# A change to a kernel

A Trainium2 kernel in raw Bass. Each change is traced through the code before it is run; then its result is given, and at the end why.

## The inputs

From the reference program:

~~~python
kernel_name = 'mk_lm_tower_d1_tok_ids512_r4_702f9e'
~~~

The reference program's inputs, by name, type and shape:

~~~text
x: int32 [4, 512]
fside_BS_event_times: float32 [4, 512]
mask_BS_i1_0: int32 [4, 512]
L0_tok_type_emb: float32 [32, 128]
L0_tok_Wq: float32 [4, 4, 128, 128]
L0_tok_bq: float32 [4, 4, 128]
L0_tok_Wk: float32 [4, 4, 128, 128]
L0_tok_bk: float32 [4, 4, 128]
L0_tok_Wv: float32 [4, 4, 128, 128]
L0_tok_bv: float32 [4, 4, 128]
L0_tok_Wo: float32 [4, 4, 128, 128]
L0_tok_bo: float32 [4, 4, 128]
L0_tok_ln_scale: float32 [4, 4, 128]
L0_tok_ln_bias: float32 [4, 4, 128]
L0_tok_final_scale: float32 [128]
L0_tok_final_bias: float32 [128]
L0_ffn_switch_w: float32 [16, 128]
L0_ffn_switch_b: float32 [16]
L0_ffn_expert_w: float32 [16, 128, 128]
L0_ffn_expert_b: float32 [16, 128]
~~~

## The kernel

This version passes the check below. Parts that the changes do not touch are left out, as marked.

~~~python
from contextlib import ExitStack
import numpy as np
import concourse.bass as bass
from concourse import mybir
F32 = mybir.dt.float32
F32R = mybir.dt.float32r
BF16 = mybir.dt.bfloat16
I32 = mybir.dt.int32
U32 = mybir.dt.uint32
ALU = mybir.AluOpType
ACT = mybir.ActivationFunctionType
AX = mybir.AxisListType
P = 128
B, S = 4, 512
NC = S // P
NT = B * NC
H, L, V, E = 4, 4, 32, 16
NG = H * L
NU = NG * B
CAP = int(1.2 * B * S / E)
EPS = 1e-5
NEG = -1e9
SCALE = 1.0 / np.sqrt(P)
BIG = 1.5 * 2.0 ** 23
TWO_PI = 2.0 * np.pi
PI1 = 6.28125
PI2 = float(np.float32(np.round((TWO_PI - PI1) * 2 ** 20) / 2 ** 20))
PI3 = float(TWO_PI - PI1 - PI2)
PI_MAX = 3.1415925
NORMS = [(0, "heads"), (0, "y"), (1, "heads"), (1, "y"), (2, "heads"), (2, "y"), (3, "heads"), (0, "x3"),
         (3, "y"), (1, "x3"), (2, "x3"), (3, "x3")]
TURNS = [(0, "y"), (1, "y"), (2, "y"), (0, "x3"), (3, "y"), (1, "x3"), (2, "x3"), (3, "x3")]
ROW_BQ, ROW_BK, ROW_BV, ROW_LNB, ROW_LNS, ROW_EB, ROW_SW, ROW_END = 0, 16, 32, 48, 64, 80, 96, 112
C_ID, C_IOTA, C_DIV, C_FOLD, C_TRI, C_END = 0, 128, 145, 209, 337, 465
def shape_constants():
    c = np.zeros((P, C_END), np.float32)
    c[:, C_ID:C_ID + P] = np.eye(P)
    fold = np.eye(P)
    fold[0, 1:] = -1.0
    fold[:, 0] = 0.0
    c[:, C_FOLD:C_FOLD + P] = fold
    c[:, C_TRI:C_TRI + P] = np.triu(np.ones((P, P)))
    rate = (2.0 * np.arange(P // 2)).astype(np.float32) * np.float32(-np.log(10000.0) / P)
    c[:, C_DIV:C_DIV + P // 2] = np.exp(rate)
    c[:, C_IOTA:C_IOTA + E] = np.arange(E)
    c[:, C_IOTA + E] = np.arange(P)
    return c
def tower(nc, ids, times, mask, type_emb, Wq, bq, Wk, bk, Wv, bv, Wo, bo, ln_scale, ln_bias,
          final_scale, final_bias, switch_w, switch_b, expert_w, expert_b, const, out):
    with ExitStack() as ctx:
        def sb(name, shape, dt=F32):
            return ctx.enter_context(nc.sbuf_tensor(name, shape, dt))
        def sem(name):
            return ctx.enter_context(nc.semaphore(name))
        bank = [ctx.enter_context(nc.psum_tensor(f"bank{i}", [P, 512], F32)) for i in range(8)]
        SC = bank[0:2]
        SA = bank[2:4]
        TB = bank[4]
        XB = bank[5]
        OB = [t[:, 0:258].rearrange("p (c d) -> p c d", c=2) for t in bank[6:8]]
        EMB = [bank[i] for i in (1, 2, 3, 7)]
        LOGIT = TB[:, 0:NC * E].rearrange("p (c e) -> p c e", e=E)
        CUM = TB[:, 0:NC * E].rearrange("p (c e) -> p c e", e=E)
        K = sb("K", [P, C_END])
        ident = K[:, C_ID:C_ID + P]
        negident = sb("negident", [P, P], BF16)
        tri = sb("tri", [P, P], BF16)
        ones = sb("ones", [P, P], BF16)
        rows = sb("rows", [ROW_END, P])
        time_rows = sb("time_rows", [NT, P])
        mask_rows = sb("mask_rows", [NT, P])
        time_cols = sb("time_cols", [P, NT])
        mask_cols = sb("mask_cols", [P, NT])
        cols = sb("cols", [P, ROW_END])
        mask_i = sb("mask_i", [NT, P], I32)
        mask_b = sb("mask_b", [P, B * S], I32)
        key_mask = sb("key_mask", [P, B, S])
        masked_all = sb("masked_all", [P, B])
        some_key = sb("some_key", [P, B])
        key_bias = sb("key_bias", [P, NT])
        fin_s = sb("fin_s", [P, P])
        fin_b = sb("fin_b", [P, P])
        sw_b = sb("sw_b", [P, 1])
        half = sb("half", [P, NC])
        eps_in = sb("eps_in", [P, NC])
        eps_sum = sb("eps_sum", [P, NC])
        ids_b = sb("ids_b", [V, B * S], I32)
# ... lines 88 to 91 left out
        X = sb("X", [P, H, B, S])
        w_raw = sb("w_raw", [P, 4, P])
        bo_row = sb("bo_row", [1, P])
        fold_t = sb("fold_t", [P, P])
        lncol = sb("lncol", [P, 2])
        bias3 = sb("bias3", [P, 3])
        w_til = sb("w_til", [P, 3, P])
        g_hi = sb("g_hi", [P, P], F32R)
        g_lo = sb("g_lo", [P, P], F32R)
        wvo = sb("wvo", [P, P])
        stats = sb("stats", [P, NC, 6])
        mv = [sb(f"mv{i}", [P, NC, 2]) for i in range(2)]
# ... lines 104 to 145 left out
        onehot_ready, emb_ready, angle_ready, wave_ready = map(sem, "onehot_ready emb_ready angle_ready wave_ready".split())
        x_ready, key_mask_ready, some_ready, mask_ready, setup = map(
            sem, "x_ready key_mask_ready some_ready mask_ready setup".split())
        x_copied = [sem(f"x_copied{b}") for b in range(B)]
        lncol_ready, fold_ready, w1_ready, w1_copied = map(sem, "lncol_ready fold_ready w1_ready w1_copied".split())
        bias3_ready, w_til_ready, w2_ready, w2_copied, w_ready = map(
            sem, "bias3_ready w_til_ready w2_ready w2_copied w_ready".split())
        stats_ready, mv_ready, veps_ready, rstd_ready, z_ready = map(
            sem, "stats_ready mv_ready veps_ready rstd_ready z_ready".split())
# ... lines 155 to 169 left out
        def unit(g, j, ahead):
            gg, b = g + (j + ahead) // B, (j + ahead) % B
            if isinstance(gg, int) and not 0 <= gg < NG:
                return None
            return gg, b, gg * B + b
        def next_pair(g):
            return None if isinstance(g, int) and g + 1 >= NG else g + 1
        def last_pair(g):
            return isinstance(g, int) and g == NG - 1
        def at_least(eng, s, n):
            if not isinstance(n, int) or n > 0:
                eng.wait_ge(s, n)
        def apart(eng, s, n):
            at_least(eng, s, n)
            if not isinstance(n, int):
                eng.sem_inc(passed, 1)
        def run_steps(step):
            def run(eng):
                for g in (-1, 0):
                    for j in range(B):
                        step(g, j)
                with eng.Fori(1, NG - 1) as g:
                    for j in range(B):
                        step(g, j)
                for j in range(B):
                    step(NG - 1, j)
                step(NG, 0)
            return run
        block = ctx.enter_context(nc.Block())
        @block.sync
        def _(sp):
# ... lines 201 to 208 left out
            def step(g, j):
                gw = next_pair(g)
                if j == 0 and gw is not None:
                    at_least(sp, w_ready, gw)
                    i = (gw % H) * L + gw // H
                    for k, w in enumerate((Wq, Wk, Wv, Wo)):
                        v = w.rearrange("h l a b -> (h l) a b")
                        sp.dma_start(w_raw[:, k, :], v[bass.ds(i, 1), :, :].rearrange("o a b -> a (o b)")).then_inc(ld_w, 16)
                    sp.dma_start(bo_row[:, :], bo.rearrange("h l d -> (h l) d")[bass.ds(i, 1), :]).then_inc(ld_w, 16)
                if isinstance(g, int) and g == -1 and j == 0:
                    sp.dma_start(ew[:, :, :], expert_w.rearrange("e f d -> f e d")).then_inc(ld_tail, 16)
                    sp.dma_start(fin_s[:, :], final_scale.unsqueeze(0).to_broadcast([P, P])).then_inc(ld_tail, 16)
                    sp.dma_start(fin_b[:, :], final_bias.unsqueeze(0).to_broadcast([P, P])).then_inc(ld_tail, 16)
                if isinstance(g, int) and (g, j) in ((-1, 1), (-1, 2), (-1, 3), (0, 0)):
                    b = g * B + j + 3
                    sp.wait_ge(x_ready, b + 1)
                    sp.dma_start(X[:, 1:H, b, :], X[:, 0:1, b, :].to_broadcast([P, H - 1, S])).then_inc(x_copied[b], 16)
            run_steps(step)(sp)
            for j in range(NT):
                sp.wait_ge(acc_ready, j + 1)
                sp.dma_start(out.rearrange("b (c p) d -> (b c) p d", p=P)[j], acc_out[j % 2][:, :]).then_inc(stored[j % 2], 16)
            for s in stored:
                sp.wait_ge(s, 16 * NT // 2)
        @block.tensor
        def _(pe):
            pe.wait_ge(ld_times, 32)
            pe.wait_ge(ld_const, 16)
            pe.transpose(bank[0][:, 0:NT], time_rows[:, :], K[0:NT, C_ID:C_ID + NT])
            pe.wait_ge(mask_rows_ready, 1)
            pe.transpose(bank[0][:, NT:2 * NT], mask_rows[:, :], K[0:NT, C_ID:C_ID + NT]).then_inc(times_turned, 1)
            pe.wait_ge(rows_ready, 1)
            pe.transpose(TB[:, 0:ROW_END], rows[:, :], K[0:ROW_END, C_ID:C_ID + ROW_END]).then_inc(cols_turned, 1)
            pe.wait_ge(onehot_ready, 1)
            for b in range(B):
                for c in range(NC):
                    mm = pe.matmul(EMB[b][:, c * P:(c + 1) * P],
                                   onehot[:, (b * NC + c) * P:(b * NC + c + 1) * P], emb[:, :],
                                   start=True, stop=True)
                mm.then_inc(emb_ready, 1)
            def scores(u, kc):
                g, b, n = u
                at_least(pe, exp_done, NC * n + kc - 1)
                if kc == 0:
                    at_least(pe, tl_ready, n + 1)
                    if isinstance(g, int) and n == 0:
                        pe.wait_ge(x_ready, B)
                ks = slice(kc * P, (kc + 1) * P)
                o = SC[kc % 2][:, :]
                pe.matmul(o, zh[b][:, ks], th[b % 2][:, :], start=True, stop=False)
                pe.matmul(o, zh[b][:, ks], tl[b % 2][:, :], start=False, stop=False)
                pe.matmul(o, zl[b][:, ks], th[b % 2][:, :], start=False, stop=True).then_inc(sc_ready, 1)
            def times_values(u, kc):
                g, b, n = u
                at_least(pe, exp_done, NC * n + kc + 1)
                if kc == 0:
                    at_least(pe, x_updated, n)
                for c in range(NC):
                    mm = pe.matmul(OB[c // 2][:, c % 2, :], prob[kc][:, c * P:(c + 1) * P],
                                   val[b][:, kc, :], start=(kc == 0 and c % 2 == 0), stop=(kc == NC - 1),
                                   skip_group_check=True)
                mm.then_inc(av_done, 1)
            def rough_scores(u, c):
                g, b, n = u
                if c == 0:
                    at_least(pe, th_ready, n + 1)
                    if isinstance(g, int) and n == 0:
                        pe.wait_ge(x_ready, 3)
                at_least(pe, max_ready, NC * n + c - 1)
                pe.matmul(SA[c % 2][:, :], th[b % 2][:, c * P:(c + 1) * P], zh[b][:, :],
                          start=True, stop=True).then_inc(sa_ready, 1)
            def turn_z(u):
                g, b, n = u
                at_least(pe, z_ready, n + 1)
                at_least(pe, v_copied, n)
                for c in range(NC):
                    mm = pe.transpose(XB[:, c * P:(c + 1) * P], z[b % 2][:, c, :], ident)
                mm.then_inc(zt_ready, 1)
            def values(u):
                g, b, n = u
                at_least(pe, zt_copied, n + 1)
                at_least(pe, w_ready, g + 1)
                for c in range(NC):
                    mm = pe.matmul(XB[:, c * P:(c + 1) * P], zT[b][:, c * P:(c + 1) * P], wvo[:, :],
                                   start=True, stop=True)
                mm.then_inc(v_ready, 1)
            def project(u):
                g, b, n = u
                at_least(pe, zlo_ready, n + 1)
                at_least(pe, tl_ready, n)
                pe.matmul(TB[:, :], g_hi[:, :], zh[b][:, :], start=True, stop=False)
                pe.matmul(TB[:, :], g_hi[:, :], zl[b][:, :], start=False, stop=False)
                pe.matmul(TB[:, :], g_lo[:, :], zh[b][:, :], start=False, stop=True).then_inc(t_ready, 1)
            def inject(u):
                g, b, n = u
                at_least(pe, max_ready, NC * (n + 1))
                for c in range(NC):
                    mm = pe.matmul(TB[0:1, c * P:(c + 1) * P], mcol[:, c:c + 1], negident[:, :],
                                   start=False, stop=True, skip_group_check=True)
                mm.then_inc(inj_ready, 1)
            def fold_1(gw, n2):
                at_least(pe, fold_ready, gw + 1)
                at_least(pe, ld_w, 80 * (gw + 1))
                if n2:
                    at_least(pe, zt_copied, n2[2] + 1)
                for k in range(3):
                    mm = pe.matmul(XB[:, k * P:(k + 1) * P], w_raw[:, k, :], fold_t[:, :], start=True, stop=True)
                mm.then_inc(w1_ready, 1)
            def fold_2(gw):
                at_least(pe, w_til_ready, gw + 1)
                at_least(pe, v_copied, gw * B - 1)
                pe.matmul(XB[:, 0:P], w_til[:, 0, :], w_til[:, 1, :], start=True, stop=True)
                pe.matmul(XB[:, P:2 * P], w_til[:, 2, :], w_raw[:, 3, :], start=True, stop=True).then_inc(w2_ready, 1)
            def turn_experts(q):
                pe.wait_ge(ew_folded, 4)
                if q:
                    pe.wait_ge(ew_ready, q)
                for k in range(4):
                    mm = pe.transpose(XB[:, k * P:(k + 1) * P], ew[:, 4 * q + k, :], ident)
                mm.then_inc(ew_turned, 1)
            def step(g, j):
                last, now, nxt, nxt2 = (unit(g, j, a) for a in (-1, 0, 1, 2))
                gw = next_pair(g)
                if now: scores(now, 0)
                if j == 2 and gw is not None: fold_2(gw)
                if last: times_values(last, 2)
                if nxt: rough_scores(nxt, 0)
                if j == 2 and gw is not None:
                    at_least(pe, w_ready, gw + 1)
                if last_pair(g) and j >= 2: turn_experts(2 * j - 4)
                if nxt2: turn_z(nxt2)
                if nxt: rough_scores(nxt, 1)
                if last: times_values(last, 3)
                if now: scores(now, 1)
                if nxt: rough_scores(nxt, 2)
                if j == 1 and gw is not None:
                    at_least(pe, v_copied, gw * B - 1)
                    fold_1(gw, nxt2)
                if nxt: rough_scores(nxt, 3)
                if now: scores(now, 2)
                if nxt2:
                    if j == 1 and gw is not None:
                        at_least(pe, w1_copied, g + 2)
                    values(nxt2)
                if last_pair(g) and j >= 2: turn_experts(2 * j - 3)
                if nxt: inject(nxt)
                if now: times_values(now, 0)
                if now: scores(now, 3)
                if now: times_values(now, 1)
                if nxt2: project(nxt2)
            run_steps(step)(pe)
            def turn_rows(b, what):
                i = TURNS.index((b, what))
                if i == 0:
                    pe.wait_ge(ew_ready, 4)
                pe.wait_ge(*((y_ready, b + 1) if what == "y" else (x3_ready, b + 1)))
                if i:
                    pe.wait_ge(turned_copied, i)
                for c in range(NC):
                    mm = pe.transpose(XB[:, c * P:(c + 1) * P], val[b][:, c, 0:P] if what == "y" else x3[:, b * NC + c, :], ident)
                mm.then_inc(turned, 1)
            def tail_values(b, kc):
                pe.wait_ge(tail_exp, NC * b + kc + 1)
                if kc == 0:
                    pe.wait_ge(*((h1_ready, b) if b else (x_updated, NU)))
                for c in range(NC):
                    mm = pe.matmul(OB[c // 2][:, c % 2, :], prob[kc][:, c * P:(c + 1) * P], val[b][:, kc, :],
                                   start=(kc == 0 and c % 2 == 0), stop=(kc == NC - 1), skip_group_check=True)
                mm.then_inc(tail_av, 1)
            def tail_scores(b, kc):
                if kc == 0:
                    pe.wait_ge(turned_copied, TURNS.index((b, "y")) + 1)
                if NC * b + kc >= 2:
                    pe.wait_ge(tail_exp, NC * b + kc - 1)
                pe.matmul(SC[kc % 2][:, :], ones[:, :], square[:, b, :, :], start=True, stop=False)
                pe.matmul(SC[kc % 2][:, :], zT[b][:, kc * P:(kc + 1) * P], zT[b][:, :],
                          start=False, stop=True).then_inc(tail_sc, 1)
            def attend(b):
                tail_scores(b, 0)
                tail_scores(b, 1)
                if b == 2: logits(0)
                tail_values(b, 0)
                tail_scores(b, 2)
                tail_values(b, 1)
                tail_scores(b, 3)
                if b < B - 1: turn_rows(b + 1, "y")
                if b == 3: logits(1)
                tail_values(b, 2)
                tail_values(b, 3)
            def logits(b):
                pe.wait_ge(turned_copied, TURNS.index((b, "x3")) + 1)
                if b:
                    pe.wait_ge(group_ready, b)
                for c in range(NC):
                    mm = pe.matmul(LOGIT[:, c, :], zT[b][:, c * P:(c + 1) * P], cols[:, ROW_SW:ROW_SW + E],
                                   start=True, stop=True)
                mm.then_inc(logit_ready, 1)
            def count_routes(b):
                pe.wait_ge(routed, b + 1)
                pe.matmul(CUM, tri[:, :], route1[:, b * NC:(b + 1) * NC, :], start=True, stop=True)
                for i in range((b + 1) * NC - 1):
                    c = max(i + 1 - b * NC, 0)
                    mm = pe.matmul(CUM[:, c:NC, :], ones[:, :], route1[:, i:i + 1, :].to_broadcast([P, NC - c, E]),
                                   start=False, stop=True, skip_group_check=True)
                mm.then_inc(cum_ready, 1)
            def turn_groups(j):
                if j < NT:
                    pe.wait_ge(xg_ready, j + 1)
                    if j >= 2:
                        pe.wait_ge(grouped_ready, j - 1)
                    for a in range(4):
                        mm = pe.transpose(SA[j % 2][:, a * P:(a + 1) * P], xg[j % 2][:, a, :], ident)
                    mm.then_inc(grouped, 1)
# ... lines 421 to 453 left out
        @block.scalar
        def _(act):
            act.dma_start(K[:, :], const).then_inc(ld_const, 16)
            act.dma_start(ids_b[:, :], ids.rearrange("b s -> (b s)").unsqueeze(0).to_broadcast([V, B * S])).then_inc(ld_ids, 16)
            act.dma_start(emb[:, :], type_emb).then_inc(ld_ids, 16)
            act.wait_ge(times_turned, 1)
            act.copy(time_cols[:, :], bank[0][:, 0:NT])
            act.copy(mask_cols[:, :], bank[0][:, NT:2 * NT]).then_inc(times_ready, 1)
            act.wait_ge(cols_turned, 1)
            act.copy(cols[:, 0:ROW_EB].rearrange("p (k l h) -> p k h l", l=L, h=H),
                     TB[:, 0:ROW_EB].rearrange("p (k h l) -> p k h l", l=L, h=H))
            act.copy(cols[:, ROW_EB:ROW_END], TB[:, ROW_EB:ROW_END]).then_inc(cols_ready, 1)
            def waves(b):
                act.wait_ge(angle_ready, b // 2 + 1)
                w = wave[:, b, :].rearrange("p (c i a) -> p c i a", c=NC, a=2)
                act.activation(w[:, :, :, 0], angle[:, b * NC:(b + 1) * NC, :], ACT.Sin)
                act.activation(w[:, :, :, 1], turns[:, b * NC:(b + 1) * NC, :], ACT.Sin, scale=-1.0, bias=half_pi[:, 0:1]).then_inc(wave_ready, 1)
            def exps(u, kc):
                g, b, n = u
                at_least(act, sc_ready, NC * n + kc + 1)
                at_least(act, av_done, NC * (n - 1) + kc + 1)
                act.activation(prob[kc][:, :], SC[kc % 2][:, :], ACT.Exp,
                               bias=key_bias[:, b * NC + kc:b * NC + kc + 1]).then_inc(exp_done, 1)
            def step(g, j):
                now, nxt, nxt2 = (unit(g, j, a) for a in (0, 1, 2))
                gw = next_pair(g)
                if isinstance(g, int) and g == -1 and j in (0, 2):
                    waves(j)
                    waves(j + 1)
                if isinstance(g, int) and (g, j) == (0, 0):
                    act.wait_ge(mask_ready, 1)
                if now: exps(now, 0)
                if j == 2 and gw is not None:
                    at_least(act, w2_ready, gw + 1)
                    act.activation(g_hi[:, :], XB[:, 0:P], ACT.Identity, scale=float(SCALE)).then_inc(w2_copied, 1)
                    act.copy(wvo[:, :], XB[:, P:2 * P]).then_inc(w2_copied, 1)
                if last_pair(g) and j >= 2: experts_high(2 * j - 4)
                if nxt2:
                    at_least(act, zt_ready, nxt2[2] + 1)
                    act.copy(zh[nxt2[1]][:, :], XB[:, :]).then_inc(zhi_ready, 1)
                    act.copy(zT[nxt2[1]][:, :], XB[:, :]).then_inc(zt_copied, 1)
                if now: exps(now, 1)
                if j == 1 and gw is not None:
                    at_least(act, w1_ready, gw + 1)
                    act.copy(w_til[:, :, :], XB[:, 0:3 * P].rearrange("p (k d) -> p k d", k=3)).then_inc(w1_copied, 1)
                if now: exps(now, 2)
                if last_pair(g) and j >= 2: experts_high(2 * j - 3)
                if nxt2:
                    at_least(act, v_ready, nxt2[2] + 1)
                    act.copy(val[nxt2[1]][:, :, 0:P], XB[:, :].rearrange("p (c d) -> p c d", c=NC)).then_inc(v_copied, 1)
                if nxt:
                    at_least(act, inj_ready, nxt[2] + 1)
                    act.activation(th[nxt[1] % 2][0:1, :], TB[0:1, :], ACT.Identity,
                                   scale=some_key[0:1, nxt[1]:nxt[1] + 1]).then_inc(row_ready, 1)
                if now: exps(now, 3)
                if nxt2:
                    if isinstance(g, int) and nxt2[2] == 0:
                        act.wait_ge(some_ready, 1)
                    at_least(act, t_ready, nxt2[2] + 1)
                    act.activation(th[nxt2[1] % 2][:, :], TB[:, :], ACT.Identity,
                                   scale=some_key[:, nxt2[1]:nxt2[1] + 1]).then_inc(th_ready, 1)
            def experts_high(q):
                act.wait_ge(ew_turned, q + 1)
                act.copy(eh[:, 4 * q:4 * q + 4, :], XB[:, :].rearrange("p (k d) -> p k d", k=4)).then_inc(ew_high, 1)
            run_steps(step)(act)
            def turned_copy(b, i):
                act.wait_ge(turned, i + 1)
                act.copy(zT[b][:, :], XB[:, :]).then_inc(turned_copied, 1)
            def attention_exps(b):
                for kc in range(NC):
                    act.wait_ge(tail_sc, NC * b + kc + 1)
                    if b:
                        act.wait_ge(tail_av, NC * (b - 1) + kc + 1)
                    act.activation(prob[kc][:, :], SC[kc % 2][:, :], ACT.Exp).then_inc(tail_exp, 1)
                    if kc == 2 and b < B - 1:
                        turned_copy(b + 1, TURNS.index((b + 1, "y")))
            def route_exps(b):
                js = slice(b * NC, (b + 1) * NC)
                act.wait_ge(lshift_ready, b + 1)
                act.activation(lexp[:, js, :], lexp[:, js, :], ACT.Exp).then_inc(lexp_ready, 1)
            def group_rows(j):
                if j < NT:
                    act.wait_ge(group_ready, j // NC + 1)
                    for a in range(4):
                        ins = act.activation(xg[j % 2][:, a, :], x3[:, j, :], ACT.Identity, scale=group[:, j, a:a + 1])
                    ins.then_inc(xg_ready, 1)
# ... lines 540 to 561 left out
        def _(dve):
            count = [0]
            def then(ins):
                count[0] += 1
                ins.then_inc(chain, 1)
                dve.wait_ge(chain, count[0])
            for t in z + [x3]:
                dve.memset(t[:, :, 0:1], 1.0)
            for t in val:
                dve.memset(t[:, :, P:P + 1], 1.0)
            dve.memset(half_pi[:, :], float(np.pi / 2))
            dve.memset(half[:, :], -0.5)
            dve.memset(eps_in[:, :], EPS)
            dve.memset(eps_sum[:, :], H * H * EPS)
            dve.memset(ones[:, :], 1.0)
            dve.wait_ge(ld_times, 32)
            dve.tensor_scalar(mask_rows[:, :], mask_i[:, :], 0, NEG, ALU.is_equal, ALU.mult).then_inc(mask_rows_ready, 1)
            dve.wait_ge(ld_rows, 16 * 8)
            sw_rows = rows[ROW_SW:ROW_SW + E, :]
            then(dve.tensor_scalar(sw_rows[:, 1:P], sw_rows[:, 1:P], sw_rows[:, 0:1], None, ALU.subtract))
            dve.tensor_copy(sw_rows[:, 0:1], sw_b[ROW_SW:ROW_SW + E, :]).then_inc(rows_ready, 1)
            dve.wait_ge(ld_const, 16)
            dve.wait_ge(ld_ids, 32)
            dve.tensor_scalar(onehot[:, :], ids_b[:, :], K[0:V, C_IOTA + E:C_IOTA + E + 1], None,
                              ALU.is_equal).then_inc(onehot_ready, 1)
            dve.tensor_copy(tri[:, :], K[:, C_TRI:C_TRI + P])
            dve.tensor_scalar(negident[:, :], ident, -1.0, None, ALU.mult).then_inc(setup, 1)
            def encode(b):
                js = slice(b * NC, (b + 2) * NC)
                n = 2 * NC
                a, k = angle[:, js, :], turns[:, js, :]
                then(dve.tensor_tensor(a, time_cols[:, js].unsqueeze(2).to_broadcast([P, n, P // 2]),
                                       K[:, C_DIV:C_DIV + P // 2].unsqueeze(1).to_broadcast([P, n, P // 2]), ALU.mult))
                then(dve.tensor_scalar(k, a, float(1.0 / TWO_PI), BIG, ALU.mult, ALU.add))
                then(dve.tensor_scalar(k, k, BIG, None, ALU.subtract))
                for part in (PI1, PI2, PI3):
                    then(dve.scalar_tensor_tensor(out=a, in0=k, scalar=-part, in1=a, op0=ALU.mult, op1=ALU.add))
                then(dve.tensor_scalar(a, a, PI_MAX, -PI_MAX, ALU.min, ALU.max))
                dve.scalar_tensor_tensor(out=k, in0=a, scalar=-1.0, in1=a, op0=ALU.mult, op1=ALU.max).then_inc(angle_ready, 1)
            def masks():
                dve.wait_ge(key_mask_ready, 1)
                then(dve.tensor_reduce(masked_all[:, :], key_mask[:, :, :], AX.X, ALU.max))
                dve.tensor_scalar(some_key[:, :], masked_all[:, :], 0.0, None, ALU.is_equal).then_inc(some_ready, 1)
                dve.wait_ge(some_ready, 1)
                for b in range(B):
                    dve.tensor_scalar(key_mask[:, b, :], key_mask[:, b, :], some_key[:, b:b + 1], None, ALU.mult)
                dve.tensor_tensor(key_bias[:, :].rearrange("p (b c) -> p b c", b=B),
                                  mask_cols[:, :].rearrange("p (b c) -> p b c", b=B),
                                  some_key[:, :].unsqueeze(2).to_broadcast([P, B, NC]), ALU.mult).then_inc(mask_ready, 1)
            dve.wait_ge(times_ready, 1)
            encode(0)
            def maxima(u, c):
                g, b, n = u
                if c == 0:
                    apart(dve, inj_ready, n)
                apart(dve, sa_ready, NC * n + c + 1)
                sa = SA[c % 2][:, :]
                dve.tensor_tensor_reduce(out=sa, in0=sa, in1=key_mask[:, b, :], scale=1.0, scalar=-3e38,
                                         op0=ALU.add, op1=ALU.max, accum_out=mcol[:, c:c + 1]).then_inc(max_ready, 1)
            def row_stats(x, n, i):
                for c in range(NC):
                    ins = dve.bn_stats(stats[:, c, :], x[:, c * P:(c + 1) * P])
                ins.then_inc(stats_ready, 1)
                apart(dve, rstd_ready, n - 1)
                apart(dve, stats_ready, n + 1)
                for c in range(NC):
                    ins = dve.bn_aggr(mv[i][:, c, :], stats[:, c, :])
                ins.then_inc(mv_ready, 1)
            def step(g, j):
                last, now, nxt, nxt2, nxt3 = (unit(g, j, a) for a in (-1, 0, 1, 2, 3))
                gw = next_pair(g)
                if nxt3 and nxt3[2] is not None and isinstance(nxt3[0], int) and nxt3[0] == 0:
                    b = nxt3[1]
                    dve.wait_ge(wave_ready, b + 1)
                    dve.wait_ge(emb_ready, b + 1)
                    dve.tensor_tensor(X[:, 0, b, :], wave[:, b, :], EMB[b][:, :], ALU.add).then_inc(x_ready, 1)
                    dve.wait_ge(x_ready, b + 1)
                if isinstance(g, int) and g == 0 and j:
                    dve.wait_ge(x_copied[j - 1], 16)
                    if j == 3:
                        dve.wait_ge(x_copied[3], 16)
                if isinstance(g, int) and (g, j) == (-1, 3):
                    dve.wait_ge(mask_ready, 1)
                if j == 2 and gw is not None:
                    at_least(dve, w2_copied, 2 * (gw + 1))
                    dve.scalar_tensor_tensor(out=g_lo[:, :], in0=XB[:, 0:P], scalar=float(SCALE), in1=g_hi[:, :].bitcast(F32),
                                             op0=ALU.mult, op1=ALU.subtract)
                    dve.tensor_tensor(wvo[0:1, :], wvo[0:1, :], bo_row[:, :], ALU.add).then_inc(w_ready, 1)
                if nxt: maxima(nxt, 0)
                if last_pair(g) and j >= 2: experts_low(2 * j - 4)
                if nxt: maxima(nxt, 1)
                if last:
                    g_, b_, n_ = last
                    at_least(dve, av_done, NC * (n_ + 1))
                    dve.reciprocal(rsum[:, 0:2], OB[0][:, :, P])
                    dve.reciprocal(rsum[:, 2:4], OB[1][:, :, P]).then_inc(rsum_ready, 1)
                    at_least(dve, rsum_ready, n_ + 1)
                    if last_pair(g_):
                        dve.wait_ge(summed, (H - 1) * (b_ + 1))
                    for c in range(NC):
                        xs = h0[:, b_, c * P:(c + 1) * P] if last_pair(g_) else X[:, g_ % H, b_, c * P:(c + 1) * P]
                        ins = dve.scalar_tensor_tensor(out=xs, in0=OB[c // 2][:, c % 2, 0:P], scalar=rsum[:, c:c + 1],
                                                       in1=xs, op0=ALU.mult, op1=ALU.add)
                    ins.then_inc(x_updated, 1)
                if nxt: maxima(nxt, 2)
                if nxt: maxima(nxt, 3)
                if last_pair(g) and j >= 2: experts_low(2 * j - 3)
                if nxt2:
                    at_least(dve, zt_copied, nxt2[2] + 1)
                    dve.tensor_tensor(zl[nxt2[1]][:, :], zT[nxt2[1]][:, :], zh[nxt2[1]][:, :].bitcast(F32),
                                      ALU.subtract).then_inc(zlo_ready, 1)
                if nxt3:
                    row_stats(X[:, nxt3[0] % H, nxt3[1], :], nxt3[2], nxt3[1] % 2)
                if nxt:
                    at_least(dve, row_ready, nxt[2] + 1)
                    t = nxt[1] % 2
                    dve.scalar_tensor_tensor(out=tl[t][:, :], in0=TB[:, :], scalar=some_key[:, nxt[1]:nxt[1] + 1],
                                             in1=th[t][:, :].bitcast(F32), op0=ALU.mult, op1=ALU.subtract).then_inc(tl_ready, 1)
                if nxt3:
                    at_least(dve, rstd_ready, nxt3[2] + 1)
                    at_least(dve, zt_ready, nxt3[2] - 1)
                    for c in range(NC):
                        ins = dve.tensor_scalar(z[nxt3[1] % 2][:, c, 1:P], X[:, nxt3[0] % H, nxt3[1], c * P + 1:(c + 1) * P],
                                                mv[nxt3[1] % 2][:, c, 0:1], rstd[nxt3[1] % 2][:, c:c + 1],
                                                ALU.subtract, ALU.mult)
                    ins.then_inc(z_ready, 1)
                if isinstance(g, int) and (g, j) == (-1, 1):
                    encode(2)
                    masks()
                if last_pair(g) and j == 1:
                    heads_norm(0)
                if last_pair(g) and j == 2:
                    encoder_output(0)
                    attention_input(0)
                if last_pair(g) and j == 3:
                    heads_norm(1)
                    encoder_output(1)
                    attention_input(1)
            def experts_low(q):
                dve.wait_ge(ew_high, q + 1)
                dve.tensor_tensor(el[:, 4 * q:4 * q + 4, :], XB[:, :].rearrange("p (k d) -> p k d", k=4),
                                  eh[:, 4 * q:4 * q + 4, :].bitcast(F32), ALU.subtract).then_inc(ew_ready, 1)
            def stats_of(b, what, x):
                i = NORMS.index((b, what))
                row_stats(x, NU + i, i % 2)
            def factors(b, what):
                i = NORMS.index((b, what))
                dve.wait_ge(rstd_ready, NU + i + 1)
                return mv[i % 2][:, :, 0], mv[i % 2][:, :, 1], rstd[i % 2]
            def normalised(out_, x, mean, factor, c):
                return dve.tensor_scalar(out_, x, mean[:, c:c + 1], factor[:, c:c + 1], ALU.subtract, ALU.mult)
            def heads_norm(b):
                dve.wait_ge(x_updated, NU - B + b + 1)
                stats_of(b, "heads", h0[:, b, :])
            def encoder_output(b):
                h3 = h0[:, b, :].rearrange("p (c d) -> p c d", c=NC)
                dve.wait_ge(ld_tail, 48)
                mean, _, factor = factors(b, "heads")
                for c in range(NC):
                    ins = normalised(h3[:, c, :], h3[:, c, :], mean, factor, c)
                then(ins)
                then(dve.tensor_tensor(h3, h3, fin_s[:, :].unsqueeze(1).to_broadcast([P, NC, P]), ALU.mult))
                then(dve.tensor_tensor(h3, h3, fin_b[:, :].unsqueeze(1).to_broadcast([P, NC, P]), ALU.add))
                stats_of(b, "y", h0[:, b, :])
            def attention_input(b):
                h3 = h0[:, b, :].rearrange("p (c d) -> p c d", c=NC)
                mean, variance, factor = factors(b, "y")
                then(dve.tensor_tensor(negsq[:, :], variance, factor[:, :], ALU.mult))
                then(dve.scalar_tensor_tensor(out=negsq[:, :], in0=negsq[:, :], scalar=-float(P), in1=factor[:, :],
                                              op0=ALU.mult, op1=ALU.mult))
                for c in range(NC):
                    normalised(val[b][:, c, 0:P], h3[:, c, :], mean, factor, c)
                dve.tensor_tensor(square[:, b, :, :], ident.unsqueeze(1).to_broadcast([P, NC, P]),
                                  negsq[:, :].unsqueeze(2).to_broadcast([P, NC, P]), ALU.mult).then_inc(y_ready, 1)
            run_steps(step)(dve)
            def attended(b):
                dve.wait_ge(tail_av, NC * (b + 1))
                dve.reciprocal(rsum[:, 0:2], OB[0][:, :, P])
                then(dve.reciprocal(rsum[:, 2:4], OB[1][:, :, P]))
                for c in range(NC):
                    ins = dve.scalar_tensor_tensor(out=h1[:, b * NC + c, :], in0=OB[c // 2][:, c % 2, 0:P], scalar=rsum[:, c:c + 1],
                                                   in1=h0[:, b, c * P:(c + 1) * P], op0=ALU.mult, op1=ALU.add)
                ins.then_inc(h1_ready, 1)
                dve.wait_ge(h1_ready, b + 1)
                stats_of(b, "x3", h1[:, b * NC:(b + 1) * NC, :].rearrange("p c d -> p (c d)"))
            def experts_input(b):
                js = slice(b * NC, (b + 1) * NC)
                mean, _, factor = factors(b, "x3")
                for c in range(NC):
                    j = b * NC + c
                    normalised(x3[:, j, 1:P], h1[:, j, 1:P], mean, factor, c)
                then(dve.tensor_tensor(x3_0[:, js], h1[:, js, 0], mean, ALU.subtract))
                dve.tensor_tensor(x3_0[:, js], x3_0[:, js], factor[:, :], ALU.mult).then_inc(x3_ready, 1)
            def route(b):
                js = slice(b * NC, (b + 1) * NC)
# ... lines 757 to 761 left out
                dve.tensor_tensor(lexp[:, js, :], logit[:, js, :], top8[:, js, 0:1].to_broadcast([P, NC, E]),
                                  ALU.subtract).then_inc(lshift_ready, 1)
                for c in range(NC):
                    ins = dve.max_index(idx8[:, b * NC + c, :], top8[:, b * NC + c, :], logit[:, b * NC + c, :])
# ... lines 766 to 768 left out
            def choose(b):
                js = slice(b * NC, (b + 1) * NC)
                dve.wait_ge(lexp_ready, b + 1)
                dve.tensor_reduce(lsum[:, js], lexp[:, js, :], AX.X, ALU.add)
                dve.wait_ge(cum_ready, b + 1)
                then(dve.scalar_tensor_tensor(out=gate[:, js, :], in0=CUM, scalar=float(CAP) + 0.5, in1=route1[:, js, :],
                                              op0=ALU.is_le, op1=ALU.mult))
                dve.tensor_reduce(group[:, js, :], gate[:, js, :].rearrange("p c (a i) -> p c a i", i=4), AX.X,
                                  ALU.add).then_inc(group_ready, 1)
                dve.tensor_reduce(member[:, js, :], gate[:, js, :].rearrange("p c (a i) -> p c i a", i=4), AX.X, ALU.add)
                then(dve.reciprocal(rprob[:, js], lsum[:, js]))
                dve.wait_ge(group_ready, b + 1)
                dve.tensor_reduce(drop[:, js], group[:, js, :], AX.X, ALU.add)
                then(dve.tensor_tensor(member[:, js, :], member[:, js, :], rprob[:, js].unsqueeze(2).to_broadcast([P, NC, 4]),
                                       ALU.mult))
                then(dve.tensor_scalar(drop[:, js], drop[:, js], -1.0, 1.0, ALU.mult, ALU.add))
                then(dve.tensor_tensor(drop[:, js], drop[:, js], rprob[:, js], ALU.mult))
                then(dve.scalar_tensor_tensor(out=x3_0[:, js], in0=x3_0[:, js], scalar=-1.0, in1=drop[:, js],
                                              op0=ALU.add, op1=ALU.mult))
                then(dve.tensor_tensor(h1[:, js, 0], h1[:, js, 0], x3_0[:, js], ALU.add))
            def grouped_low(j):
                dve.wait_ge(grouped_high, j + 1)
                dve.tensor_tensor(tl[j % 2][:, :], SA[j % 2][:, :], th[j % 2][:, :].bitcast(F32),
                                  ALU.subtract).then_inc(grouped_ready, 1)
            def add_experts(j):
                a = acc[j % 2][:, :]
                then(dve.scalar_tensor_tensor(out=a, in0=x3[:, j, :], scalar=drop[:, j:j + 1], in1=h1[:, j, :],
                                              op0=ALU.mult, op1=ALU.add))
                dve.wait_ge(expert_out, j + 1)
                if j >= 2:
                    dve.wait_ge(stored[j % 2], 16 * (j // 2))
                for i in range(4):
                    ins = dve.scalar_tensor_tensor(out=a if i < 3 else acc_out[j % 2][:, :], in0=SC[j % 2][:, i * P:(i + 1) * P],
                                                   scalar=member[:, j, i:i + 1], in1=a, op0=ALU.mult, op1=ALU.add)
                    if i < 3:
                        then(ins)
# ... lines 805 to 832 left out
        def _(pool):
            def fold_matrix(gw):
                pool.tensor_copy(lncol[:, 0:1], cols[:, bass.ds(ROW_LNS + gw, 1)])
                pool.tensor_copy(lncol[:, 1:2], cols[:, bass.ds(ROW_LNB + gw, 1)]).then_inc(lncol_ready, 1)
                apart(pool, w1_ready, gw)
                apart(pool, lncol_ready, gw + 1)
                pool.tensor_scalar(fold_t[:, 1:P], K[:, C_FOLD + 1:C_FOLD + P], lncol[:, 0:1], None, ALU.mult)
                pool.tensor_copy(fold_t[:, 0:1], lncol[:, 1:2]).then_inc(fold_ready, 1)
            def normaliser(n, i, eps):
                at_least(pool, mv_ready, n + 1)
                pool.tensor_tensor(veps[i][:, :], mv[i][:, :, 1], eps[:, :], ALU.add).then_inc(veps_ready, 1)
                at_least(pool, veps_ready, n + 1)
                at_least(pool, z_ready, n - 1)
                pool.tensor_tensor(rstd[i][:, :], veps[i][:, :], half[:, :], ALU.pow).then_inc(rstd_ready, 1)
            def head_sums(b):
                pool.wait_ge(x_updated, (NG - 2) * B + b + 1)
                for h in range(1, H):
                    pool.tensor_tensor(h0[:, b, :], X[:, 0, b, :] if h == 1 else h0[:, b, :], X[:, h, b, :],
                                       ALU.add).then_inc(summed, 1)
                    if h < H - 1:
                        pool.wait_ge(summed, (H - 1) * b + h)
            def step(g, j):
                now, nxt2, nxt3 = (unit(g, j, a) for a in (0, 2, 3))
                gw = next_pair(g)
                if j == 0 and gw is not None:
                    fold_matrix(gw)
                if j == 1 and gw is not None:
                    pool.tensor_copy(bias3[:, :], cols[:, 0:3 * NG].rearrange("p (k g) -> p g k", k=3)[:, bass.ds(gw, 1), :]
                                     .rearrange("p o k -> p (o k)")).then_inc(bias3_ready, 1)
                    at_least(pool, bias3_ready, gw + 1)
                    at_least(pool, w1_copied, gw + 1)
                    pool.tensor_tensor(w_til[:, :, 0], w_til[:, :, 0], bias3[:, :], ALU.add).then_inc(w_til_ready, 1)
                if last_pair(g):
                    head_sums(j)
                if nxt3:
                    normaliser(nxt3[2], nxt3[1] % 2, eps_in)
                if isinstance(g, int) and g == 0:
                    q = slice(4 * j, 4 * j + 4)
                    if j == 0:
                        pool.wait_ge(ld_tail, 48)
                    pool.tensor_tensor(ew[:, q, 1:P], ew[:, q, 1:P], ew[:, q, 0:1].to_broadcast([P, 4, P - 1]),
                                       ALU.subtract).then_inc(ew_sub, 1)
                    pool.wait_ge(ew_sub, j + 1)
                    pool.tensor_copy(ew[:, q, 0], cols[:, ROW_EB + 4 * j:ROW_EB + 4 * j + 4]).then_inc(ew_folded, 1)
            pool.wait_ge(ld_mask, 16)
            pool.tensor_scalar(key_mask[:, :, :].rearrange("p b s -> p (b s)"), mask_b[:, :], 0, NEG,
                               ALU.is_equal, ALU.mult).then_inc(key_mask_ready, 1)
            pool.wait_ge(setup, 1)
            pool.wait_ge(cols_ready, 1)
            run_steps(step)(pool)
            for n, (b, what) in enumerate(NORMS, NU):
                pool.wait_ge(mv_ready, n + 1)
                pool.tensor_tensor(veps[n % 2][:, :], mv[n % 2][:, :, 1], (eps_sum if what == "heads" else eps_in)[:, :],
                                   ALU.add).then_inc(veps_ready, 1)
                pool.wait_ge(veps_ready, n + 1)
                pool.tensor_tensor(rstd[n % 2][:, :], veps[n % 2][:, :], half[:, :], ALU.pow).then_inc(rstd_ready, 1)
_INS = ["x", "fside_BS_event_times", "mask_BS_i1_0", "L0_tok_type_emb", "L0_tok_Wq", "L0_tok_bq", "L0_tok_Wk",
# ... lines 890 to 892 left out
def kernel(**inputs):
# ... lines 894 to 897 left out
    for name in _INS:
        a = np.ascontiguousarray(inputs[name])
        arrays[f"in_{name}"] = a
        args.append(nc.dram_tensor(f"in_{name}", a.shape, mybir.dt.from_np(a.dtype), kind="ExternalInput").ap())
    const = shape_constants()
    arrays["in_const"] = const
    args.append(nc.dram_tensor("in_const", const.shape, F32, kind="ExternalInput").ap())
    args.append(nc.dram_tensor("out_h", (B, S, P), F32, kind="ExternalOutput").ap())
# ... lines 906 to 909 left out
~~~

## The check

Each version is built for the chip and then run in the instruction-level simulator with its race detector on. The run must end, and the outputs must be finite and agree with the reference within bounds. A version can fail by a data race, a semaphore race, a deadlock, NaN or inf, wrong values, a read of memory that it has not written, or a refusal by the build. The simulator fills memory that was never written with NaN and refuses most reads of bytes that still belong to an earlier tile.

## Change 1, to the kernel above

~~~diff
--- before.py
+++ after.py
@@ -58,7 +58,7 @@
         TB = bank[4]
         XB = bank[5]
         OB = [t[:, 0:258].rearrange("p (c d) -> p c d", c=2) for t in bank[6:8]]
-        EMB = [bank[i] for i in (1, 2, 3, 7)]
+        EMB = [bank[i] for i in (1, 2, 6, 7)]
         LOGIT = TB[:, 0:NC * E].rearrange("p (c e) -> p c e", e=E)
         CUM = TB[:, 0:NC * E].rearrange("p (c e) -> p c e", e=E)
         K = sb("K", [P, C_END])
@@ -250,8 +250,6 @@
                 at_least(pe, exp_done, NC * n + kc - 1)
                 if kc == 0:
                     at_least(pe, tl_ready, n + 1)
-                    if isinstance(g, int) and n == 0:
-                        pe.wait_ge(x_ready, B)
                 ks = slice(kc * P, (kc + 1) * P)
                 o = SC[kc % 2][:, :]
                 pe.matmul(o, zh[b][:, ks], th[b % 2][:, :], start=True, stop=False)
@@ -262,6 +260,8 @@
                 at_least(pe, exp_done, NC * n + kc + 1)
                 if kc == 0:
                     at_least(pe, x_updated, n)
+                    if isinstance(g, int) and n == 0:
+                        pe.wait_ge(x_ready, B)
                 for c in range(NC):
                     mm = pe.matmul(OB[c // 2][:, c % 2, :], prob[kc][:, c * P:(c + 1) * P],
                                    val[b][:, kc, :], start=(kc == 0 and c % 2 == 0), stop=(kc == NC - 1),
@@ -272,7 +272,7 @@
                 if c == 0:
                     at_least(pe, th_ready, n + 1)
                     if isinstance(g, int) and n == 0:
-                        pe.wait_ge(x_ready, 3)
+                        pe.wait_ge(x_ready, 2)
                 at_least(pe, max_ready, NC * n + c - 1)
                 pe.matmul(SA[c % 2][:, :], th[b % 2][:, c * P:(c + 1) * P], zh[b][:, :],
                           start=True, stop=True).then_inc(sa_ready, 1)
@@ -477,9 +477,12 @@
             def step(g, j):
                 now, nxt, nxt2 = (unit(g, j, a) for a in (0, 1, 2))
                 gw = next_pair(g)
-                if isinstance(g, int) and g == -1 and j in (0, 2):
-                    waves(j)
-                    waves(j + 1)
+                if isinstance(g, int) and (g, j) == (-1, 0):
+                    waves(0)
+                    waves(1)
+                if isinstance(g, int) and (g, j) == (-1, 3):
+                    waves(2)
+                    waves(3)
                 if isinstance(g, int) and (g, j) == (0, 0):
                     act.wait_ge(mask_ready, 1)
                 if now: exps(now, 0)
@@ -598,10 +601,11 @@
                     then(dve.scalar_tensor_tensor(out=a, in0=k, scalar=-part, in1=a, op0=ALU.mult, op1=ALU.add))
                 then(dve.tensor_scalar(a, a, PI_MAX, -PI_MAX, ALU.min, ALU.max))
                 dve.scalar_tensor_tensor(out=k, in0=a, scalar=-1.0, in1=a, op0=ALU.mult, op1=ALU.max).then_inc(angle_ready, 1)
-            def masks():
+            def some_keys():
                 dve.wait_ge(key_mask_ready, 1)
                 then(dve.tensor_reduce(masked_all[:, :], key_mask[:, :, :], AX.X, ALU.max))
                 dve.tensor_scalar(some_key[:, :], masked_all[:, :], 0.0, None, ALU.is_equal).then_inc(some_ready, 1)
+            def masks():
                 dve.wait_ge(some_ready, 1)
                 for b in range(B):
                     dve.tensor_scalar(key_mask[:, b, :], key_mask[:, b, :], some_key[:, b:b + 1], None, ALU.mult)
@@ -630,6 +634,11 @@
             def step(g, j):
                 last, now, nxt, nxt2, nxt3 = (unit(g, j, a) for a in (-1, 0, 1, 2, 3))
                 gw = next_pair(g)
+                if j == 2 and gw is not None:
+                    at_least(dve, w2_copied, 2 * (gw + 1))
+                    dve.scalar_tensor_tensor(out=g_lo[:, :], in0=XB[:, 0:P], scalar=float(SCALE), in1=g_hi[:, :].bitcast(F32),
+                                             op0=ALU.mult, op1=ALU.subtract)
+                    dve.tensor_tensor(wvo[0:1, :], wvo[0:1, :], bo_row[:, :], ALU.add).then_inc(w_ready, 1)
                 if nxt3 and nxt3[2] is not None and isinstance(nxt3[0], int) and nxt3[0] == 0:
                     b = nxt3[1]
                     dve.wait_ge(wave_ready, b + 1)
@@ -642,11 +651,6 @@
                         dve.wait_ge(x_copied[3], 16)
                 if isinstance(g, int) and (g, j) == (-1, 3):
                     dve.wait_ge(mask_ready, 1)
-                if j == 2 and gw is not None:
-                    at_least(dve, w2_copied, 2 * (gw + 1))
-                    dve.scalar_tensor_tensor(out=g_lo[:, :], in0=XB[:, 0:P], scalar=float(SCALE), in1=g_hi[:, :].bitcast(F32),
-                                             op0=ALU.mult, op1=ALU.subtract)
-                    dve.tensor_tensor(wvo[0:1, :], wvo[0:1, :], bo_row[:, :], ALU.add).then_inc(w_ready, 1)
                 if nxt: maxima(nxt, 0)
                 if last_pair(g) and j >= 2: experts_low(2 * j - 4)
                 if nxt: maxima(nxt, 1)
@@ -672,6 +676,8 @@
                                       ALU.subtract).then_inc(zlo_ready, 1)
                 if nxt3:
                     row_stats(X[:, nxt3[0] % H, nxt3[1], :], nxt3[2], nxt3[1] % 2)
+                if isinstance(g, int) and (g, j) == (-1, 1):
+                    some_keys()
                 if nxt:
                     at_least(dve, row_ready, nxt[2] + 1)
                     t = nxt[1] % 2
@@ -685,7 +691,7 @@
                                                 mv[nxt3[1] % 2][:, c, 0:1], rstd[nxt3[1] % 2][:, c:c + 1],
                                                 ALU.subtract, ALU.mult)
                     ins.then_inc(z_ready, 1)
-                if isinstance(g, int) and (g, j) == (-1, 1):
+                if isinstance(g, int) and (g, j) == (-1, 2):
                     encode(2)
                     masks()
                 if last_pair(g) and j == 1:
~~~

### Trace

1. Hunks in order.
- `EMB` becomes banks 1, 2, 6, 7 (batch 2 moves from bank 3 to bank 6, which is `OB[0]`).
- `scores` loses `pe.wait_ge(x_ready, B)`.
- `times_values` gains that wait at kc 0, n 0.
- `rough_scores` waits for `x_ready` 2 instead of 3.
- ACT issues `waves(2)`, `waves(3)` at (-1,3) instead of (-1,2).
- `masks` is split, and its first half becomes `some_keys`.
- The DVE block that writes `g_lo`, `wvo` and increments `w_ready` moves ahead of the X addition and the `x_copied` waits.
- `some_keys()` runs at (-1,1) before the z writes; `encode(2)` and `masks()` run at the end of (-1,2).

2. Units. From `unit`, at (-1,1) only nxt3 = b0 exists. At (-1,2) nxt3 = b1 and nxt2 = b0. At (-1,3) nxt3 = b2, nxt2 = b1, nxt = b0. At (0,0) nxt3 = b3, nxt2 = b2, nxt = b1, now = b0. So X is written for b0 at (-1,1), b1 at (-1,2), b2 at (-1,3) and b3 at (0,0), giving `x_ready` 1, 2, 3, 4.

3. Banks 2 and 3. `rough_scores` of n 0 runs at (-1,3). Its c 0 writes `SA[0]`, bank 2, where EMB b1 lies. DVE reads that bank in the X addition that raises `x_ready` to 2, and the PE waits for 2. The c 1 write goes to bank 3, which no EMB holds now. Would 2 instead of 3 expose anything? EMB b2 is in bank 6, which `rough_scores` never touches. Closed by `pe.wait_ge(x_ready, 2)`.

4. Banks 0 and 1. `scores(now, 0)` at (0,0) writes bank 0, last read by ACT's `time_cols` and `mask_cols` copies. It waits for `tl_ready` 1, which DVE raises after `dve.wait_ge(times_ready, 1)`, so those reads are over. `scores` kc 1 writes bank 1, where EMB b0 was. The PE has already waited for `x_ready` 2 in `rough_scores`, so b0's read is complete. Removing the wait for 4 costs nothing here.

5. Banks 6 and 7. Can a PE write to `OB` meet the X additions of b2 or b3? The first `OB` writer is `times_values(now, 0)` at (0,0); at that step `last` is None, and at (-1,j) both are None. At kc 0 with n 0 it waits for `x_ready` 4, after both reads. The kc 1 call follows on the same queue. Bank 6 between the embedding matmuls and then has no other user: `XB` is bank 5 and `TB` bank 4. The Trainium skill's PSUM page says that two engines on one bank and quadrant collide; the wait keeps them apart.

6. has_written bits on bank 6. The embedding matmuls set bits over columns 0..511. `times_values` kc 0, c 0 has start=True and clears the bank's bits; c 1 finds them clear and overwrites; later kc accumulate. Bank 7 follows the same pattern with c 2 and 3. Each embedding matmul has start=True on its own columns and never accumulates, so clearing bits loses no data.

7. Moved DVE block. It now opens (-1,2) with a wait for `w2_copied` 2. The chain is: Pool `fold_matrix(0)` at (-1,0), PE `fold_1` at (-1,1) (nxt2 is None there), ACT `w1_copied`, Pool `w_til_ready`, PE `fold_2` at (-1,2), ACT's two copies. Does any link need X b1 or `wave_ready` 2? None does: Pool's work for `w_til` precedes its `normaliser` at (-1,1), and that needs only b0's `mv_ready`. No cycle.

8. Same block in other trips. In the Fori, g is not an int, so neither the X addition nor the `x_copied` waits are emitted, and DVE's order is the same as before. At (0,2) the block only passes `dve.wait_ge(x_copied[1], 16)`; it touches no X. For g 15, gw is None. The overwrite of `g_lo` stays guarded: `w2_copied` implies `fold_2` finished, and the Trainium skill's TensorE page says matmuls complete in program order, so the earlier `project` reads are over. `bo_row` is covered by `fold_1`'s wait on `ld_w` 80*(gw+1). `w_ready` is still attached to the later of the two DVE writes.

9. Deferred waves. ACT at (-1,3) begins with `act.wait_ge(angle_ready, 2)`, raised by `encode(2)` at the end of DVE's (-1,2). Does DVE reach it? At (-1,2) DVE needs `w2_copied` 2, `wave_ready` 2 (from `waves(1)` at (-1,0)), `emb_ready` 2, `zt_copied` 1 and `rstd_ready` 2. `zt_copied` 1 comes from ACT's (-1,2), after PE `turn_z`, which needs `w_ready` 1 and `z_ready` 1; both precede. `rstd_ready` 2 comes from Pool after DVE's `row_stats`. ACT's own (-1,2) tail needs `v_ready`, `some_ready` and `t_ready`, all fed by DVE work before `encode(2)`. So ACT reaches (-1,3), and DVE's X b2 there waits for `wave_ready` 3. No circular wait.

10. (0,0). DVE's X b3 waits for `wave_ready` 4, given by `waves(3)` in ACT's (-1,3) before any other work there. PE at (0,0) can block in `times_values` for `x_ready` 4, but DVE increments it at the head of its (0,0), after (-1,3). DVE's (-1,3) needs PE's `rough_scores`, `inject`, `turn_z` and ACT's `row_ready`, all from (-1,3). Closed.

11. Buffers of `encode(2)`. It writes columns 8..15 of `angle` and `turns`; `waves(0)` and `waves(1)` read 0..7. Whether `angle`, `turns` or `wave` share bytes with another tensor is not printed, so nothing is concluded from it. Their dependent chain keeps the `then` waits.

12. Masks. `some_keys` waits for `key_mask_ready`, reduces, chains, and raises `some_ready`. `masks` waits for `some_ready` before reading `some_key`, and writes `key_mask` after the reduction has completed through `then`. `mask_cols` is covered by `times_ready`. First readers: `maxima` at (-1,3), after `dve.wait_ge(mask_ready, 1)`; `exps` at (0,0), after ACT's wait on the same; the `th` activation at (-1,2), after `some_ready`. The first `tl` use on DVE is (-1,3). Every value is written before it is read.

13. Semaphores. `x_ready`, `some_ready`, `mask_ready`, `angle_ready` and `w_ready` each keep a single incrementing engine and the same totals. `wave_ready` still counts 1..4 in order. No new operand forms or memory appear.

14. Weighing. The riskiest new access is EMB b2 in bank 6 against the first `OB` matmul; `pe.wait_ge(x_ready, B)` in `times_values` closes it, and `pe.wait_ge(x_ready, 2)` closes bank 2. The deferred `waves` and `encode(2)` form no cycle. The forecast is a pass, with the unprinted buffer definitions as the remaining doubt.

Verdict before the run: it passes the check (chance of passing: 90 in 100).

### Result

The version passed the check.

## Why change 1 passed

A near version deadlocked:

~~~text
DeadlockException: Deadlock detected!
simulate(): machine quiescent with 17 timeline(s) still parked — deadlock:
  core 0 I-1754: parked on SemWait { wait: SyncWait { sync_type: semaphore, id: 142, ant_name: Some("zt_ready"), wait_mode: sem_ge_imm, wait_value: Some(2), wait_reg: None }, receive_overhead_ns: 8 }
  core 0 I-202: parked on SemWait { wait: SyncWait { sync_type: semaphore, id: 119, ant_name: Some("x_ready"), wait_mode: sem_ge_imm, wait_value: Some(3), wait_reg: None }, receive_overhead_ns: 29 }
[cut]
~~~

From that version to this one:

~~~diff
--- before.py
+++ after.py
@@ -59,5 +59,5 @@
         XB = bank[5]
         OB = [t[:, 0:258].rearrange("p (c d) -> p c d", c=2) for t in bank[6:8]]
-        EMB = [bank[i] for i in (1, 2, 3, 7)]
+        EMB = [bank[i] for i in (1, 2, 6, 7)]
         LOGIT = TB[:, 0:NC * E].rearrange("p (c e) -> p c e", e=E)
         CUM = TB[:, 0:NC * E].rearrange("p (c e) -> p c e", e=E)
@@ -251,6 +251,4 @@
                 if kc == 0:
                     at_least(pe, tl_ready, n + 1)
-                    if isinstance(g, int) and n == 0:
-                        pe.wait_ge(x_ready, B)
                 ks = slice(kc * P, (kc + 1) * P)
                 o = SC[kc % 2][:, :]
@@ -263,4 +261,6 @@
                 if kc == 0:
                     at_least(pe, x_updated, n)
+                    if isinstance(g, int) and n == 0:
+                        pe.wait_ge(x_ready, B)
                 for c in range(NC):
                     mm = pe.matmul(OB[c // 2][:, c % 2, :], prob[kc][:, c * P:(c + 1) * P],
@@ -273,5 +273,5 @@
                     at_least(pe, th_ready, n + 1)
                     if isinstance(g, int) and n == 0:
-                        pe.wait_ge(x_ready, 3)
+                        pe.wait_ge(x_ready, 2)
                 at_least(pe, max_ready, NC * n + c - 1)
                 pe.matmul(SA[c % 2][:, :], th[b % 2][:, c * P:(c + 1) * P], zh[b][:, :],
@@ -481,4 +481,7 @@
                     waves(0)
                     waves(1)
+                if isinstance(g, int) and (g, j) == (-1, 3):
+                    waves(2)
+                    waves(3)
                 if isinstance(g, int) and (g, j) == (0, 0):
                     act.wait_ge(mask_ready, 1)
@@ -507,7 +510,4 @@
                                    scale=some_key[0:1, nxt[1]:nxt[1] + 1]).then_inc(row_ready, 1)
                 if now: exps(now, 3)
-                if isinstance(g, int) and (g, j) == (-1, 3):
-                    waves(2)
-                    waves(3)
                 if nxt2:
                     if isinstance(g, int) and nxt2[2] == 0:
~~~

The easiest break is the start-up order at (-1,3). ACT now issues `waves(2)` and `waves(3)` at the head of that step, before `at_least(act, zt_ready, nxt2[2] + 1)`. They need only `angle_ready` 2, which DVE's `encode(2)` raises in (-1,2).

The near version issued them after `exps(now, 3)`. Its message names `zt_ready` 2 and `x_ready` 3, and the code closes the ring. PE waits in `rough_scores(nxt, 0)` for `x_ready` 3. DVE likely waits for `wave_ready` 3. ACT waits for `zt_ready` 2, and PE's `turn_z(nxt2)` stands behind the blocked call.

By the code, lowering the wait to 2 with late waves would not suffice (not run). ACT would still need `inj_ready` 1, hence `max_ready` 4, while `maxima` follows DVE's wait for `wave_ready` 3.

The lower wait is safe because `EMB` batch 2 left bank 3 for bank 6. The first `OB` matmul in bank 6 is held by `pe.wait_ge(x_ready, B)` in `times_values`. The deciding rule comes from the code: each queue runs in order, so an increment placed behind a wait that depends on it never fires.

The trace in hindsight. The forecast was right. Steps 9 and 10 decided it: they place `waves(2)` and `waves(3)` before ACT's other work in (-1,3), trace `angle_ready` 2 to `encode(2)`, and find no ring. Steps 3 and 5 close the bank moves. The recount agrees: `x_ready` rises 1, 2, 3, 4 at (-1,1), (-1,2), (-1,3), (0,0), and `encode(2)` covers columns 8..15. 

Step 14 ranks bank 6 as the riskiest access, while the near version fell on the wave order, which steps 9 and 10 had closed. Step 11 left open whether `angle`, `turns` or `wave` share bytes with another tensor; the pass shows no conflict in the simulator there, and says nothing of the chip.

To carry over. When a producer is deferred within a software-pipelined start-up, list every wait that stands before it on its own queue, and check that none depends, through the other engines, on the value it produces.
